# A change to a kernel

A Trainium2 kernel in raw Bass. Each change is traced through the code before it is run; then its result is given, and at the end why.

## The inputs

From the reference program:

~~~python
kernel_name = 'mk_flamingo_gated_d1_seqx_r4_f7a218'
~~~

The reference program's inputs, by name, type and shape:

~~~text
x: float32 [16, 112, 256]
ctx_1024: float32 [16, 375, 256]
mask_BxS2_bk0: bool [16, 375]
g_xattn: float32 [1]
g_ffn: float32 [1]
L0_xattn_ln_x_w: float32 [256]
L0_xattn_ln_x_b: float32 [256]
L0_xattn_ln_l_w: float32 [256]
L0_xattn_ln_l_b: float32 [256]
L0_xattn_Wq: float32 [256, 512]
L0_xattn_Wkv: float32 [256, 1024]
L0_xattn_q_scale: float32 [64]
L0_xattn_k_scale: float32 [64]
L0_xattn_Wo: float32 [512, 256]
L0_xattn_ln_o_w: float32 [256]
L0_xattn_ln_o_b: float32 [256]
L0_ffn_Wg: float32 [256, 8]
L0_ffn_W1: float32 [8, 256, 1024]
L0_ffn_b1: float32 [8, 1024]
L0_ffn_W2: float32 [8, 1024, 256]
L0_ffn_b2: float32 [8, 256]
~~~

## The kernel

This version passes the check below. Parts that the changes do not touch are left out, as marked.

~~~python
from contextlib import ExitStack
import concourse.bass as bass
from concourse import mybir
ALU = mybir.AluOpType
ACT = mybir.ActivationFunctionType
AX = mybir.AxisListType
F32 = mybir.dt.float32
F32R = mybir.dt.float32r
BF16 = mybir.dt.bfloat16
F16 = mybir.dt.float16
I32 = mybir.dt.int32
U32 = mybir.dt.uint32
U8 = mybir.dt.uint8
P = 128
# ... lines 15 to 22 left out
    def __init__(self, half, par, batches, steady=False):
        self.half, self.par, self.steady = half, par, steady
        self.s = s = 2 * half + par
        self.norm = steady or 0 <= s + 2 < batches
        self.project = steady or 0 <= s + 1 < batches
        self.heads = steady or 0 <= s < batches
        self.tail = steady or 0 <= s - 1 < batches
        self.gate = steady or 0 <= s - 2 < batches
    def at(self, k):
        return self.s + k, (self.par + k) % 2, self.half + (self.par + k) // 2
# ... lines 33 to 35 left out
):
    B, S, D = x.shape
    M = ctx_1024.shape[1]
    DH = q_scale.shape[0]
    INNER = Wq.shape[1]
    H = INNER // DH
    E, _, FF = W1.shape
    KD = D // P
    KI = INNER // P
# ... lines 45 to 47 left out
    KEYS = M + S
    KT = 4
    KR = (KEYS + KT - 1) // KT
    KP = KR * KT
# ... lines 52 to 55 left out
    TRIES = 3
    BITS = 16
# ... lines 58 to 75 stand in the diff
        return start + sum(len(t_present(Slot(s // 2, s % 2, B), bank)) for s in range(2, slot.s))
# ... lines 77 to 89 stand in the diff
            return
        eng.wait_ge(sem, count)
    def run_slots(eng, do):
        for slot in FIRST:
# ... lines 94 to 97 left out
        for slot in LAST:
            do(slot)
    with ExitStack() as stack:
        def sb(name, shape, dt=F32):
            return stack.enter_context(nc.sbuf_tensor(name, shape, dt))
        def ps(name, shape, dt=F32):
            return stack.enter_context(nc.psum_tensor(name, shape, dt))
        def sem(name):
            return stack.enter_context(nc.semaphore(name))
# ... lines 107 to 117 left out
        wg = sb("wg", [P, KD, E])
        gains = sb("gains", [P, 2])
        tanhs = sb("tanhs", [P, 2])
        qk = sb("qk", [P, 2])
# ... lines 122 to 128 stand in the diff
        carry = sb("carry", [S, P, 5], BF16)
        ids_i = sb("ids_i", [S, B * E], I32)
        tok_i = sb("tok_i", [S, B * E], I32)
# ... lines 132 to 135 left out
        wkv = sb("wkv", [P, 2, KD, 2 * INNER], F32R)
        wq = sb("wq", [P, 2, KD, INNER], F32R)
# ... lines 138 to 151 left out
        var_eps2 = sb("var_eps2", [P, 1])
        rstd2 = sb("rstd2", [P, 1])
# ... lines 154 to 165 stand in the diff
        qT = sb("qT", [P, 2, 2, KI, S], F32R)
        qT_low = sb("qT_low", [P, 2, KI, S], F32R)
        V = sb("V", [P, 2, KT, INNER])
        nm = sb("nm", [S, 2, KP])
# ... lines 170 to 176 left out
        oT = sb("oT", [P, 2, KI, S], F32R)
# ... lines 178 to 186 left out
        x2T = sb("x2T", [P, KD, S])
# ... lines 188 to 215 left out
        eqT = sb("eqT", [S, P], BF16)
        chosenT = sb("chosenT", [S, P], BF16)
# ... lines 218 to 223 stand in the diff
        idx = sb("idx", [S, 2, ST], I32)
        idx_y = sb("idx_y", [S, 2, ST], I32)
# ... lines 226 to 238 left out
        bankK = ps("bankK", [P, 512])
        bankV = ps("bankV", [P, 512])
# ... lines 241 to 245 left out
        small_in = sem("small_in")
# ... lines 247 to 249 left out
        x1_out = [sem("x1_out0"), sem("x1_out1")]
# ... lines 251 to 256 stand in the diff
        waited = sem("waited")
# ... lines 258 to 268 left out
        t_full, t_free = [sem("t_full0"), sem("t_full1")], [sem("t_free0"), sem("t_free1")]
        k_full, k_free = sem("k_full"), sem("k_free")
        kn_done = sem("kn_done")
        sq_done, ss_done, max_done, rn_done = sem("sq_done"), sem("ss_done"), sem("max_done"), sem("rn_done")
        v_full, v_free = sem("v_full"), sem("v_free")
        nm_done = sem("nm_done")
        s_full, neg_done, exp_done = sem("s_full"), sem("neg_done"), sem("exp_done")
        p_full, p_free = sem("p_full"), sem("p_free")
        pv_done = sem("pv_done")
# ... lines 278 to 299 left out
        w1_high, w1_low, w2_high, w2_low = sem("w1_high"), sem("w1_low"), sem("w2_high"), sem("w2_low")
# ... lines 301 to 307 stand in the diff
        wo_raw = raw2[:, KD * INNER:KD * INNER + KI * D].rearrange("p (k n) -> p k n", k=KI)
        SIDES = (slice(0, DH), slice(DH, P))
        def pieces(n, width, flat=False):
            if flat:
                return lambda bank: bank[:, 0:n * width]
            return lambda bank: bank[:, 0:n * width].rearrange("p (c k) -> p c k", c=n)
        def products(out, lhs, rhs, first, last):
            for n, (a, b) in enumerate(((0, 0), (0, 1), (1, 0))):
                mm = nc.tensor.matmul(out, lhs(a), rhs(b), start=first and n == 0, stop=last and n == 2)
            return mm
        @block.sync
        def _(sp):
            def load_raw(slot, k):
                b, par, n = slot.at(k)
                wait_for(sp, z0_done, b - 1)
                wait_for(sp, xn_done, b - 1)
                sp.dma_start(ctx_in[:, par, :, :], ctx_1024[b].rearrange("(p r) d -> p r d", r=R)).then_inc(raw_in[par], 16)
                sp.dma_start(x_in[:, par, :], x[b]).then_inc(raw_in[par], 16)
            def load_res(slot, k):
                b, par, n = slot.at(k)
                wait_for(sp, x1_done, b - 1)
                sp.dma_start(x_res[:, par, :], x[b]).then_inc(res_in[par], 16)
            for par in range(2):
                sp.sem_inc(x1_out[par], 16)
                sp.sem_inc(x2_out[par], 16)
            start = Slot(0, 0, B)
            load_raw(start, 0)
            for n, row in enumerate((ln_x_w, ln_x_b)):
                sp.dma_start(ctx_w[:, n, :], row.partition_broadcast(P)).then_inc(rows_in, 16)
            for n, row in enumerate((ln_l_w, ln_l_b)):
                sp.dma_start(lat_w[:, n, :], row.partition_broadcast(P)).then_inc(rows_in, 16)
            sp.dma_start(wkv_raw, Wkv.rearrange("(k p) n -> p k n", p=P)).then_inc(wkv_in, 16)
            load_raw(start, 1)
            sp.dma_start(wq_raw, Wq.rearrange("(k p) n -> p k n", p=P)).then_inc(wq_in, 16)
            for n, row in enumerate((ln_o_w, ln_o_b)):
                sp.dma_start(o_w[:, n, :], row.partition_broadcast(P)).then_inc(small_in, 16)
            for n, g in enumerate((g_xattn, g_ffn)):
                sp.dma_start(gains[:, n:n + 1], g.partition_broadcast(P)).then_inc(small_in, 16)
            for n, s_ in enumerate((q_scale, k_scale)):
                for half in range(P // DH):
                    sp.dma_start(qk[half * DH:(half + 1) * DH, n:n + 1], s_.rearrange("(p o) -> p o", o=1)).then_inc(qk_in, 16)
            sp.dma_start(mask8[:, :], mask.rearrange("b m -> (b m)").partition_broadcast(S)).then_inc(mask_in, 16)
# ... lines 350 to 356 stand in the diff
                    b, par, n = slot.at(-2)
                    wait_for(sp, x2_done, b + 1)
                    sp.dma_start(tokens.rearrange("(b t) d -> b t d", t=S)[b], x2[:, par, :]).then_inc(x2_out[par], 16)
                if slot.steady or 2 <= slot.s + 4 < B:
                    load_raw(slot, 4)
                if slot.tail:
                    b, par, n = slot.at(-1)
                    wait_for(sp, x1_done, b + 1)
                    sp.dma_start(out[b], x1[:, par, :]).then_inc(x1_out[par], 16)
# ... lines 366 to 369 left out
            sp.wait_ge(w_low, 3)
            sp.dma_start(raw1[:, :].rearrange("p (k n) -> p k n", k=KD), W1[0].rearrange("(k p) n -> p k n", p=P)).then_inc(w1_in, 16)
            sp.dma_start(raw2[:, :].rearrange("p (k n) -> p k n", k=KF), W2[0].rearrange("(k p) n -> p k n", p=P)).then_inc(w2_in, 16)
            with sp.Fori(LOOP[0], LOOP[1] - 1) as half:
                for par in range(2):
# ... lines 375 to 380 stand in the diff
                wait_for(sp, w2_low, e)
                sp.dma_start(raw2[:, :].rearrange("p (k n) -> p k n", k=KF), W2[e].rearrange("(k p) n -> p k n", p=P)).then_inc(w2_in, 16)
            with sp.Fori(1, E) as e:
                load_expert(e)
        @block.gpsimd
        def _(pool):
# ... lines 387 to 391 left out
            nc.gpsimd.iota(tok_i[:, :], [[0, B * E]], base=0, channel_multiplier=1).then_inc(iota_done, 1)
            pool.wait_ge(pool_set, 1)
            def do(slot):
# ... lines 395 to 409 left out
                def rnorms(m):
                    b, _, _ = slot.at(1)
                    rows = KR if m < KT else S
                    wait_for(pool, ss_done, 5 * b + m + 1)
                    settle(pool)
                    nc.gpsimd.tensor_scalar(ss_max[0:rows, m, :], ss[0:rows, m, :], L2_EPS ** 2, None, ALU.max).then_inc(max_done, 1)
                    wait_for(pool, max_done, 5 * b + m + 1)
                    nc.gpsimd.tensor_tensor(rnorm[0:rows, m, :], ss_max[0:rows, m, :], minus_half[0:rows, 0:H], ALU.pow).then_inc(rn_done, 1)
                def context_times():
# ... lines 419 to 427 stand in the diff
                    b, _, _ = slot.at(2)
                    wait_for(pool, zc_mul, b + 1)
                    b_row = ctx_w[0:CP, 1:2, :].to_broadcast([CP, R, D])
                    nc.gpsimd.tensor_tensor(z[0:CP, 0:R, :], z[0:CP, 0:R, :], b_row, ALU.add).then_inc(zc_done, 1)
                def latents_rstd():
                    b, _, _ = slot.at(2)
                    wait_for(pool, mv2_done, b + 1)
                    settle(pool)
                    nc.gpsimd.tensor_scalar(var_eps2[0:S, :], mean_var2[0:S, 1:2], LN_EPS, None, ALU.add).then_inc(eps2_done, 1)
                    wait_for(pool, eps2_done, b + 1)
                    nc.gpsimd.tensor_tensor(rstd2[0:S, :], var_eps2[0:S, :], minus_half[0:S, 0:1], ALU.pow).then_inc(rstd2_done, 1)
                def latents_affine():
                    b, _, _ = slot.at(2)
                    wait_for(pool, z0x_done, b + 1)
                    nc.gpsimd.tensor_tensor(z[0:S, R, :], z0[0:S, R, :], lat_w[0:S, 0, :], ALU.mult).then_inc(zl_mul, 1)
                    wait_for(pool, zl_mul, b + 1)
                    nc.gpsimd.tensor_tensor(z[0:S, R, :], z[0:S, R, :], lat_w[0:S, 1, :], ALU.add).then_inc(zl_done, 1)
                def output_rstd():
                    b, par, n = slot.at(-1)
                    wait_for(pool, wo_mv, b + 1)
                    settle(pool)
                    nc.gpsimd.tensor_scalar(ve_o[:, :], mv_o[:, 1:2], LN_EPS, None, ALU.add).then_inc(wo_eps, 1)
                    wait_for(pool, wo_eps, b + 1)
                    nc.gpsimd.tensor_tensor(rstd_o[:, :], ve_o[:, :], minus_half[0:S, 0:1], ALU.pow).then_inc(wo_rstd, 1)
                def residual():
# ... lines 453 to 458 left out
                    nc.gpsimd.tensor_tensor(x1[:, par, :], x1[:, par, :], o_w[0:S, 1, :], ALU.add).then_inc(yb_done, 1)
# ... lines 460 to 478 stand in the diff
                if slot.norm:
                    context_times()
                if slot.project:
# ... lines 482 to 497 stand in the diff
                wait_for(pool, ext_full, 2 * (e - 1))
# ... lines 499 to 564 left out
            for par in range(2):
                pool.wait_ge(y_out[par], 16 * ST * (E // 2))
        @block.scalar
        def _(act):
            act.wait_ge(wkv_in, 16)
            nc.scalar.activation(wkv[:, 0, :, :], wkv_raw, ACT.Copy).then_inc(w_high, 1)
            act.wait_ge(wq_in, 16)
            nc.scalar.activation(wq[:, 0, :, :], wq_raw, ACT.Copy).then_inc(w_high, 1)
            def small_products():
                act.wait_ge(small_in, 16 * N_SMALL)
                nc.scalar.activation(tanhs[:, :], gains[:, :], ACT.Tanh).then_inc(tanh_done, 1)
                act.wait_ge(wo_in, 16)
                nc.scalar.activation(wo[:, 0, :, :], wo_raw, ACT.Copy).then_inc(w_high, 1)
            def empty_t(slot, name, dst, cols):
                bank = t_bank_of(name)
                wait_for(act, t_full[bank], t_number(slot, name))
                nc.scalar.activation(dst, cols(bankT[bank]), ACT.Copy).then_inc(t_free[bank], 1)
            def high_t(slot, name, dst, cols, **kw):
                bank = t_bank_of(name)
                wait_for(act, t_full[bank], t_number(slot, name))
                nc.scalar.activation(dst, cols(bankT[bank]), ACT.Copy, **kw).then_inc(t_high, 1)
            def take_k(slot, m):
                b, _, _ = slot.at(1)
                rows = KR if m < KT else S
# ... lines 589 to 596 stand in the diff
                nc.scalar.activation(V[0:KR, par, t, :], bankV[0:KR, 0:INNER], ACT.Copy).then_inc(v_free, 1)
            def empty_k(slot, t):
                b, par, _ = slot.at(1)
                wait_for(act, t_full[t_bank_of(f"kT{t}")], t_number(slot, f"kT{t}"))
                for side, rows in enumerate(SIDES):
                    last = nc.scalar.activation(kT[rows, par, side, :, t * KR:(t + 1) * KR],
                                                pieces(KI, KR)(bankT[t_bank_of(f"kT{t}")])[rows], ACT.Copy)
                last.then_inc(t_high, 1)
            def empty_q(slot):
                b, par, _ = slot.at(1)
                wait_for(act, qk_done, 1)
                wait_for(act, t_full[t_bank_of("qT")], t_number(slot, "qT"))
                for side, rows in enumerate(SIDES):
                    last = nc.scalar.activation(qT[rows, par, side, :, :], pieces(KI, S)(bankT[t_bank_of("qT")])[rows],
                                                ACT.Copy, scale=qk_scale[rows, 0:1])
                last.then_inc(t_high, 1)
            def repeat_q(slot):
                b, par, _ = slot.at(1)
                wait_for(act, t_high, high_number(slot, "qT"))
                for side, rows in enumerate(SIDES):
                    last = nc.scalar.activation(qT[SIDES[1 - side], par, side, :, :],
                                                qT[rows, par, side, :, :].bitcast(F32), ACT.Copy)
                last.then_inc(q_twice, 1)
            def exp(slot, h):
                b, par, _ = slot.at(0)
                wait_for(act, neg_done, H * b + h + 1)
                wait_for(act, p_full, H * b + h - 1)
# ... lines 624 to 627 left out
            def empty_p(n, h):
                wait_for(act, p_full, n)
                wait_for(act, pv_done, n - 2)
                nc.scalar.activation(pT[0:KR, h % 2, :, :],
                                     bankP[0:KR, 0:KT * S].rearrange("p (t s) -> p t s", t=KT),
                                     ACT.Copy).then_inc(p_free, 1)
            def do(slot):
# ... lines 635 to 663 stand in the diff
                    if h == 0 and slot.tail:
                        empty_p(H * b, H - 1)
                    if h > 0 and slot.heads:
                        empty_p(H * b + h, h - 1)
# ... lines 668 to 688 stand in the diff
                act.wait_ge(t_free[bank], T_ALL[bank])
            nc.scalar.activation(sig[:, :], logits[:, :], ACT.Sigmoid).then_inc(sig_done, 1)
            def highs(e, par):
                wait_for(act, w1_in, 16 * (e + 1))
                wait_for(act, h_full, KF * (e - 1))
                nc.scalar.activation(w1[:, par, 0, :, :].rearrange("p k n -> p (k n)"), raw1[:, :], ACT.Copy).then_inc(w1_high, 1)
                wait_for(act, w2_in, 16 * (e + 1))
                wait_for(act, y_full, 2 * (e - 1))
                nc.scalar.activation(w2[:, par, 0, :, :].rearrange("p k n -> p (k n)"), raw2[:, :], ACT.Copy).then_inc(w2_high, 1)
            def high_ex(e):
                for kc in range(KD):
                    wait_for(act, ext_full, 2 * e + kc + 1)
                    nc.scalar.activation(exT[:, 0, kc, :], bankX[kc][:, 0:CAP], ACT.Copy).then_inc(ext_high, 1)
# ... lines 702 to 709 left out
            nc.scalar.activation(b1T[:, :], bankT[1][:, 0:E * KF], ACT.Copy).then_inc(b1_done, 1)
# ... lines 711 to 722 left out
        def _(dve):
            dve.wait_ge(iota_done, 1)
            nc.vector.tensor_scalar(ident[:, :], diff[:, :], float(P), None, ALU.is_equal)
# ... lines 726 to 732 stand in the diff
            n_steps = [1]
# ... lines 734 to 775 left out
            def norm_end(slot):
                b, _, _ = slot.at(2)
                wait_for(dve, rstd2_done, b + 1)
                wait_for(dve, zl_mul, b)
                nc.vector.tensor_scalar(z0[0:S, R, :], xn[:, :], mean_var2[0:S, 0:1], rstd2[0:S, :],
                                        ALU.subtract, ALU.mult).then_inc(z0x_done, 1)
            def sum_squares(slot, m):
                b, _, _ = slot.at(1)
                rows = KR if m < KT else S
                wait_for(dve, sq_done, 5 * b + m + 1)
                wait_for(dve, max_done, 5 * (b - 1) + m + 1)
                nc.vector.tensor_reduce(ss[0:rows, m, :], sq[0:rows, m % 2, :].rearrange("p (h d) -> p h d", h=H),
                                        AX.X, ALU.add).then_inc(ss_done, 1)
            def unit(slot, m):
# ... lines 790 to 796 stand in the diff
                        wait_for(dve, t_full[t_bank_of(f"kT{m - 2}")], t_number(slot, f"kT{m - 2}"))
                    dst = kn[0:rows, m % 2, :]
                else:
                    dst = qn[:, :]
                wait_for(dve, k_free, 5 * b + m + 1)
                nc.vector.tensor_tensor(dst.rearrange("p (h d) -> p h d", h=H), src, scale, ALU.mult).then_inc(kn_done, 1)
# ... lines 803 to 808 left out
            def negated(slot, h):
# ... lines 810 to 812 left out
                wait_for(dve, s_full, H * b + h + 1)
                wait_for(dve, exp_done, H * b + h - 1)
# ... lines 815 to 817 left out
            def divide(slot):
                b, par, _ = slot.at(-1)
                wait_for(dve, exp_done, H * (b + 1))
                nc.vector.reciprocal(rden[:, :], den[:, par, :]).then_inc(rden_done, 1)
                wait_for(dve, rden_done, b + 1)
                wait_for(dve, pv_done, H * (b + 1))
                if slot.s is not None and (slot.gate):
                    wait_for(dve, wo_full, b)
                nc.vector.tensor_tensor(on[:, :].rearrange("s (h d) -> s h d", h=H),
                                        bankO[0:S, 0:INNER].rearrange("s (h d) -> s h d", h=H),
                                        rden[:, :].unsqueeze(2).to_broadcast([S, H, DH]), ALU.mult).then_inc(on_done, 1)
            def out_stats(slot):
                b, _, _ = slot.at(-1)
                wait_for(dve, wo_full, b + 1)
                nc.vector.bn_stats(stat_o[:, :], bankV[0:S, 0:D]).then_inc(wo_stat, 1)
# ... lines 833 to 854 left out
            def low_t(slot, name, dst, cols, high):
                bank = t_bank_of(name)
# ... lines 857 to 863 stand in the diff
                bank = t_bank_of(f"kT{t}")
                wait_for(dve, t_high, high_number(slot, f"kT{t}"))
                for side, rows in enumerate(SIDES):
                    last = nc.vector.tensor_tensor(kT[SIDES[1 - side], par, side, :, cols], pieces(KI, KR)(bankT[bank])[rows],
                                                   kT[rows, par, side, :, cols].bitcast(F32), ALU.subtract)
                last.then_inc(t_free[bank], 1)
            def low_q(slot):
                b, par, _ = slot.at(1)
                bank = t_bank_of("qT")
                wait_for(dve, t_high, high_number(slot, "qT"))
                for side, rows in enumerate(SIDES):
                    last = nc.vector.scalar_tensor_tensor(
                        out=qT_low[rows, par, :, :], in0=pieces(KI, S)(bankT[bank])[rows], scalar=qk_scale[rows, 0:1],
                        in1=qT[rows, par, side, :, :].bitcast(F32), op0=ALU.mult, op1=ALU.subtract)
                last.then_inc(t_free[bank], 1)
            def low_o(slot):
                low_t(slot, "oT", oT[:, 1, :, :], pieces(KI, S), oT[:, 0, :, :])
            def low_weights(n, parts, raw):
                dve.wait_ge(w_high, n + 1)
                nc.vector.tensor_tensor(parts[:, 1, :, :], raw, parts[:, 0, :, :].bitcast(F32), ALU.subtract).then_inc(w_low, 1)
            def small_products():
                dve.wait_ge(tanh_done, 1)
                dve.wait_ge(small_in, 16 * N_SMALL)
                nc.vector.tensor_scalar(o_w[:, :, :], o_w[:, :, :], tanhs[:, 0:1], None, ALU.mult).then_inc(const_done, 1)
                dve.wait_ge(w_high, 3)
                nc.vector.tensor_tensor(wo[:, 1, :, :], wo_raw, wo[:, 0, :, :].bitcast(F32), ALU.subtract).then_inc(w_low, 1)
            def do(slot):
                if not slot.steady and slot.s == -1:
# ... lines 892 to 957 stand in the diff
            nc.vector.tensor_scalar(tied[:, :], logits[:, :], SIGMOID_ONE, 0.0, ALU.min, ALU.add).then_inc(tied_done, 1)
# ... lines 959 to 1057 left out
            def results(e, par, n):
# ... lines 1059 to 1061 left out
                for half in range(2):
                    wait_for(dve, y_full, 2 * e + half + 1)
                    nc.vector.tensor_tensor(y_b[:, 2 * half:2 * half + 2, :],
                                            bankY[half][0:S, 0:2 * D].rearrange("s (t d) -> s t d", t=2),
                                            b2_all[:, bass.ds(e, 1), :].to_broadcast([S, 2, D]), ALU.add).then_inc(y_free, 1)
# ... lines 1067 to 1071 left out
            def expert(e, par, n, more=2):
# ... lines 1073 to 1077 left out
                results(e, par, n)
                if more > 1:
# ... lines 1080 to 1085 stand in the diff
            for par in range(2):
                expert(par, par, 0)
            with dve.Fori(1, E // 2 - 1) as n:
# ... lines 1089 to 1094 left out
        def _(pe):
            pe.wait_ge(const_done, 1)
            def t_bank(slot, name):
                bank = t_bank_of(name)
                wait_for(pe, t_free[bank], t_number(slot, name) - 1)
                return bankT[bank], t_full[bank]
# ... lines 1101 to 1107 stand in the diff
                for r in range(R):
                    nc.tensor.transpose(bank[:, r * CP:(r + 1) * CP], z[0:CP, r, kc * P:(kc + 1) * P], ident[0:CP, 0:CP])
# ... lines 1110 to 1121 stand in the diff
                b, _, _ = slot.at(1)
# ... lines 1123 to 1129 stand in the diff
                b, _, _ = slot.at(1)
                if t != 2 or not slot.tail:
                    wait_for(pe, v_free, KT * b + t)
# ... lines 1133 to 1139 stand in the diff
                b, _, _ = slot.at(1)
                wait_for(pe, kn_done, 5 * b + t + 1)
                bank, full = t_bank(slot, f"kT{t}")
                for c in range(KI):
                    last = nc.tensor.transpose(bank[:, c * KR:(c + 1) * KR], kn[0:KR, t % 2, c * P:(c + 1) * P],
                                               ident[0:KR, 0:KR])
                last.then_inc(full, 1)
            def transpose_q(slot):
                b, _, _ = slot.at(1)
                wait_for(pe, kn_done, 5 * b + KT + 1)
                bank, full = t_bank(slot, "qT")
                for c in range(KI):
                    last = nc.tensor.transpose(bank[:, c * S:(c + 1) * S], qn[:, c * P:(c + 1) * P], ident[0:S, 0:S])
                last.then_inc(full, 1)
# ... lines 1154 to 1161 stand in the diff
                nc.tensor.matmul(bankS[0:S, h % 2, 0:KP], qT[:, par, side, h // 2, :], kT[:, par, side, h // 2, :],
                                 start=True, stop=False)
                nc.tensor.matmul(bankS[0:S, h % 2, 0:KP], qT_low[rows, par, h // 2, :], kT[rows, par, side, h // 2, :],
# ... lines 1165 to 1172 left out
            def attend(n, b, par, h):
                wait_for(pe, p_free, n)
                if h == 0:
                    wait_for(pe, on_done, b)
                    wait_for(pe, v_free, KT * (b + 1))
# ... lines 1178 to 1180 left out
                last.then_inc(pv_done, 1)
# ... lines 1182 to 1188 left out
            def project_out(slot):
# ... lines 1190 to 1192 left out
                if slot.project:
                    wait_for(pe, v_free, KT * (b + 2) + 2)
                else:
                    wait_for(pe, v_free, KT * B)
# ... lines 1197 to 1208 left out
            def gate_logits(slot):
                wait_for(pe, small_in, 16 * N_SMALL)
                t_taken(slot, "x2T")
                bank, full = t_bank(slot, "gate")
                for kc in range(KD):
                    last = nc.tensor.matmul(bank[0:S, 0:E], x2T[:, kc, :], wg[:, kc, :], start=(kc == 0), stop=(kc == KD - 1))
                last.then_inc(full, 1)
            def do(slot):
                for h in range(H):
# ... lines 1218 to 1242 stand in the diff
                    if h > 0 and slot.heads:
                        transpose_p(H * b + h, h - 1)
                    if h < 2 and slot.tail:
                        b1_, par1, _ = slot.at(-1)
                        attend(H * b - 1 + h, b1_, par1, H - 2 + h)
                    if h >= 2 and slot.heads:
                        attend(H * b + h - 1, b, par, h - 2)
# ... lines 1250 to 1270 stand in the diff
            run_slots(pe, do)
            pe.wait_ge(tied_done, 1)
# ... lines 1273 to 1288 left out
            nc.tensor.transpose(bankT[1][:, 0:E * KF], b1_rows[:, :], ident[0:E * KF, 0:E * KF]).then_inc(b1_full, 1)
            def find(e, par):
                wait_for(pe, carry_done, e + 1)
                wait_for(pe, gate_sum, 2 * e)
                for b in range(B):
                    if b % HOT == 0:
                        wait_for(pe, hot_done, e * (B // HOT) + b // HOT + 1)
# ... lines 1296 to 1317 left out
            def expert_out(e, par, n):
                wait_for(pe, w2_low, e + 1)
                for half in range(2):
                    wait_for(pe, y_free, 2 * (e - 1) + half + 1)
                    for t in range(2):
                        rows = (2 * half + t) * S
# ... lines 1324 to 1369 left out
~~~

## The check

Each version is built for the chip and then run in the instruction-level simulator with its race detector on. The run must end, and the outputs must be finite and agree with the reference within bounds. A version can fail by a data race, a semaphore race, a deadlock, NaN or inf, wrong values, a read of memory that it has not written, or a refusal by the build. The simulator fills memory that was never written with NaN and refuses most reads of bytes that still belong to an earlier tile.

## Change 1, to the kernel above

~~~diff
--- before.py
+++ after.py
@@ -58,18 +58,19 @@
     assert CP * R == M and ST * S == CAP and B * E == P and KEYS < 512
     tokens = nc.dram_tensor("tokens_scratch", [TOK, D], F32).ap()
     out_rows = out.rearrange("b t d -> (b t) d")
-    T_ORDER = ("xT0", "xT1", "x2T", "oT", "kT0", "gate", "kT1", "kT2", "kT3", "qT")
+    T_ORDER = ("kT0", "oT", "kT1", "kT2", "x2T", "kT3", "xT0", "gate", "qT", "xT1")
     def t_bank_of(name):
         return T_ORDER.index(name) % 2
     def t_present(slot, bank):
         return [n for n in T_ORDER[bank::2]
-                if (slot.tail if n == "oT" else slot.gate if n in ("x2T", "gate") else slot.project)]
+                if (slot.tail if n == "oT" else slot.gate if n in ("x2T", "gate")
+                    else slot.norm if n in ("xT0", "xT1") else slot.project)]
     FIRST = [Slot(-1, 0, B), Slot(-1, 1, B), Slot(0, 0, B), Slot(0, 1, B)]
     LOOP = (1, B // 2 - 1)
     LAST = [Slot(B // 2 - 1, 0, B), Slot(B // 2 - 1, 1, B), Slot(B // 2, 0, B), Slot(B // 2, 1, B)]
     def t_before(slot, bank):
         start = sum(len(t_present(s, bank)) for s in FIRST)
-        if slot.steady or 2 <= slot.s <= B - 1:
+        if slot.steady or 2 <= slot.s <= B - 2:
             return start + (slot.s - 2) * (len(T_ORDER) // 2)
         if slot.s < 2:
             return sum(len(t_present(s, bank)) for s in FIRST if s.s < slot.s)
@@ -77,13 +78,14 @@
     def t_number(slot, name):
         bank = t_bank_of(name)
         return t_before(slot, bank) + t_present(slot, bank).index(name) + 1
+    def highs_present(slot):
+        return [n for n in T_ORDER if n not in ("x2T", "gate") and n in t_present(slot, t_bank_of(n))]
     def high_number(slot, name):
-        names = [n for n in T_ORDER if n not in ("x2T", "gate") and n in t_present(slot, t_bank_of(n))]
-        if slot.steady or 1 <= slot.s <= B - 1:
-            before = 14 + (slot.s - 1) * 8
+        if slot.steady or 2 <= slot.s <= B - 2:
+            before = sum(len(highs_present(s)) for s in FIRST) + (slot.s - 2) * 8
         else:
-            before = 7 * (slot.s + 1) if slot.s < 1 else 14 + (B - 2) * 8 + (slot.s - B + 1)
-        return before + names.index(name) + 1
+            before = sum(len(highs_present(Slot(s // 2, s % 2, B))) for s in range(-2, slot.s))
+        return before + highs_present(slot).index(name) + 1
     T_ALL = [t_before(Slot(B // 2 + 1, 0, B), bank) for bank in range(2)]
     def wait_for(eng, sem, count):
         if isinstance(count, int) and count <= 0:
@@ -122,7 +124,6 @@
         qk_scale = sb("qk_scale", [P, 1])
         b1_rows = sb("b1_rows", [E * KF, P])
         b1T = sb("b1T", [P, E * KF])
-        b2_all = sb("b2_all", [S, E, D])
         logits = sb("logits", [S, B * E])
         x1 = sb("x1", [S, 2, D])
         x2 = sb("x2", [S, 2, D])
@@ -154,12 +155,12 @@
         z0 = sb("z0", [P, 4, D])
         xn = sb("xn", [S, D])
         z = sb("z", [P, 4, D])
-        xT = sb("xT", [P, 2, KD, KP], F32R)
+        xT = sb("xT", [P, 2, 2, KD, KP], F32R)
         sq = sb("sq", [P, 2, INNER])
         ss = sb("ss", [P, 5, H])
         ss_max = sb("ss_max", [P, 5, H])
         rnorm = sb("rnorm", [P, 5, H])
-        kraw = sb("kraw", [P, 3, INNER])
+        kraw = sb("kraw", [P, 2, INNER])
         kn = sb("kn", [P, 2, INNER])
         qn = sb("qn", [S, INNER])
         kT = sb("kT", [P, 2, 2, KI, KP], F32R)
@@ -218,6 +219,7 @@
         place = sb("place", [S, P])
         sig = sb("sig", [S, P])
         rest = sb("rest", [S, P])
+        b2_all = sb("b2_all", [S, E, D])
         onehot = sb("onehot", [S, B, CAP], BF16)
         carry_e = sb("carry_e", [S, 2, B, 5], BF16)
         idx_f = sb("idx_f", [S, ST])
@@ -251,6 +253,7 @@
         x2_out = [sem("x2_out0"), sem("x2_out1")]
         w1_in, w2_in = sem("w1_in"), sem("w2_in")
         rows_in = sem("rows_in")
+        b2_in = sem("b2_in")
         ex_in = [sem("ex_in0"), sem("ex_in1")]
         y_out = [sem("y_out0"), sem("y_out1")]
         iota_done = sem("iota_done")
@@ -301,7 +304,7 @@
         carry_done = sem("carry_done")
         y_full, y_free, y_done = sem("y_full"), sem("y_free"), sem("y_done")
         v_exp, gate_sum = sem("v_exp"), sem("gate_sum")
-        N_SMALL = 7
+        N_SMALL = 6
         block = stack.enter_context(nc.Block())
         wkv_raw = raw1[:, :].rearrange("p (k n) -> p k n", k=KD)
         wq_raw = raw2[:, 0:KD * INNER].rearrange("p (k n) -> p k n", k=KD)
@@ -350,7 +353,6 @@
             sp.dma_start(wo_raw, Wo.rearrange("(k p) n -> p k n", p=P)).then_inc(wo_in, 16)
             sp.dma_start(wg[:, :, :], Wg.rearrange("(k p) n -> p k n", p=P)).then_inc(small_in, 16)
             sp.dma_start(b1_rows[:, :], b1.rearrange("e (k p) -> (e k) p", p=P)).then_inc(small_in, 16)
-            sp.dma_start(b2_all[:, :, :], b2.partition_broadcast(S)).then_inc(small_in, 16)
             sp.dma_start(x_res[:, 0, :], x[0]).then_inc(res_in[0], 16)
             def do(slot):
                 if slot.gate:
@@ -375,6 +377,9 @@
                     do(Slot(half, par, B, steady=True))
             for slot in [Slot(B // 2 - 2, 0, B), Slot(B // 2 - 2, 1, B)] + LAST:
                 do(slot)
+            for bank in range(2):
+                sp.wait_ge(t_free[bank], T_ALL[bank])
+            sp.dma_start(b2_all[:, :, :], b2.partition_broadcast(S)).then_inc(b2_in, 16)
             def load_expert(e):
                 wait_for(sp, w1_low, e)
                 sp.dma_start(raw1[:, :].rearrange("p (k n) -> p k n", k=KD), W1[e].rearrange("(k p) n -> p k n", p=P)).then_inc(w1_in, 16)
@@ -419,9 +424,8 @@
                     b, _, _ = slot.at(2)
                     wait_for(pool, rows_in, 16 * 4)
                     wait_for(pool, z0_done, b + 1)
-                    if slot.project:
-                        for kc in range(KD):
-                            wait_for(pool, t_full[t_bank_of(f"xT{kc}")], t_number(slot, f"xT{kc}"))
+                    for bank in range(2):
+                        wait_for(pool, t_full[bank], t_before(slot, bank))
                     w_row = ctx_w[0:CP, 0:1, :].to_broadcast([CP, R, D])
                     nc.gpsimd.tensor_tensor(z[0:CP, 0:R, :], z0[0:CP, 0:R, :], w_row, ALU.mult).then_inc(zc_mul, 1)
                 def context_plus():
@@ -460,19 +464,6 @@
                     wait_for(pool, yb_done, b + 1)
                     wait_for(pool, res_in[par], 16 * (n + 1))
                     nc.gpsimd.tensor_tensor(x1[:, par, :], x1[:, par, :], x_res[:, par, :], ALU.add).then_inc(x1_done, 1)
-                if not slot.tail:
-                    if slot.project:
-                        for m in range(KT + 1):
-                            rnorms(m)
-                    if slot.norm:
-                        if not slot.project:
-                            latents_rstd()
-                        context_times()
-                        context_plus()
-                        if slot.project:
-                            latents_rstd()
-                        latents_affine()
-                    return
                 if slot.project:
                     rnorms(0)
                     rnorms(1)
@@ -482,16 +473,16 @@
                     rnorms(2)
                 if slot.norm:
                     context_plus()
+                    latents_rstd()
                 if slot.project:
                     rnorms(3)
                 if slot.norm:
-                    latents_rstd()
-                output_rstd()
+                    latents_affine()
                 if slot.project:
                     rnorms(4)
-                if slot.norm:
-                    latents_affine()
-                residual()
+                if slot.tail:
+                    output_rstd()
+                    residual()
             run_slots(pool, do)
             def gather(e, par, n):
                 wait_for(pool, idx_done, e + 1)
@@ -589,8 +580,8 @@
                 wait_for(act, k_full, 5 * b + m + 1)
                 wait_for(act, ss_done, 5 * b + (m - 1 if m else 0))
                 nc.scalar.activation(sq[0:rows, m % 2, :], bankK[0:rows, 0:INNER], ACT.Square).then_inc(sq_done, 1)
-                wait_for(act, kn_done, 5 * b + (m - 2 if m < 2 else m - 1 if m < KT else 0))
-                nc.scalar.activation(kraw[0:rows, m % 2 if m < KT else 2, :], bankK[0:rows, 0:INNER], ACT.Copy).then_inc(k_free, 1)
+                wait_for(act, kn_done, 5 * b + (m - 1 if m >= 2 else -m))
+                nc.scalar.activation(kraw[0:rows, m % 2, :], bankK[0:rows, 0:INNER], ACT.Copy).then_inc(k_free, 1)
             def empty_v(slot, t):
                 b, par, _ = slot.at(1)
                 wait_for(act, v_full, KT * b + t + 1)
@@ -635,29 +626,16 @@
                 for h in range(H):
                     if not slot.steady and slot.s == -1 and h == 1:
                         small_products()
-                    if h == 0 and slot.project:
-                        high_t(slot, "xT0", xT[:, 0, 0, 0:KEYS], pieces(1, KEYS, flat=True))
-                    if h == 3 and slot.gate:
+                    if h == 5 and slot.gate:
                         empty_t(slot, "x2T", x2T[:, :, :], pieces(KD, S))
-                    if slot.project:
-                        if h == 5:
-                            empty_k(slot, 2)
-                        if h == 6:
-                            empty_k(slot, 3)
-                        if h == 7:
-                            empty_q(slot)
+                    if h >= H - KD and slot.norm:
+                        kc = h - (H - KD)
+                        high_t(slot, f"xT{kc}", xT[:, slot.par, 0, kc, 0:KEYS], pieces(1, KEYS, flat=True))
                     if slot.heads:
                         exp(slot, h)
-                    if slot.project:
-                        if h == 2:
-                            take_k(slot, 1)
-                        if h == 3:
-                            take_k(slot, 2)
-                        if h == 4:
-                            take_k(slot, 3)
-                        if h == 5:
-                            take_k(slot, 4)
-                    if h == 4 and slot.gate:
+                    if slot.project and h < KT + 1:
+                        take_k(slot, h)
+                    if h == 6 and slot.gate:
                         b, _, _ = slot.at(-2)
                         empty_t(slot, "gate", logits[:, bass.ds(b * E, E)], lambda bank: bank[0:S, 0:E])
                     b, _, _ = slot.at(0)
@@ -668,21 +646,15 @@
                     if h == 3 and slot.tail:
                         high_t(slot, "oT", oT[:, 0, :, :], pieces(KI, S))
                     if slot.project:
-                        if h == 0:
-                            high_t(slot, "xT1", xT[:, 0, 1, 0:KEYS], pieces(1, KEYS, flat=True))
-                        if h == 1:
-                            take_k(slot, 0)
-                            empty_v(slot, 0)
-                        if h == 2:
-                            empty_v(slot, 1)
-                        if h == 3:
-                            empty_k(slot, 0)
-                        if h == 4:
-                            empty_k(slot, 1)
+                        if h < 2:
+                            empty_v(slot, h)
+                        if 2 <= h < 2 + KT:
+                            empty_k(slot, h - 2)
                         if h == 6:
+                            empty_q(slot)
+                            repeat_q(slot)
                             empty_v(slot, 2)
                         if h == 7:
-                            repeat_q(slot)
                             empty_v(slot, 3)
             run_slots(act, do)
             for bank in range(2):
@@ -726,7 +698,7 @@
             nc.vector.tensor_scalar(same[:, :], diff[:, :], E - 1, None, ALU.bitwise_and).then_inc(v_step, 1)
             nc.vector.memset(nm[:, :, M:KEYS], 0.0)
             nc.vector.memset(nm[:, :, KEYS:KP], MASKED)
-            nc.vector.memset(xT[:, :, :, KEYS:KP].bitcast(F32), 0.0)
+            nc.vector.memset(xT[:, :, :, :, KEYS:KP].bitcast(F32), 0.0)
             nc.vector.memset(ones_b[:, :], 1.0)
             nc.vector.tensor_scalar(upto[:, :], diff[:, :], float(P), None, ALU.is_ge)
             nc.vector.tensor_scalar(before_e[:, :], diff[:, :], float(P), None, ALU.is_gt).then_inc(const_done, 1)
@@ -790,7 +762,7 @@
                 b, _, _ = slot.at(1)
                 rows = KR if m < KT else S
                 wait_for(dve, rn_done, 5 * b + m + 1)
-                src = kraw[0:rows, m % 2 if m < KT else 2, :].rearrange("p (h d) -> p h d", h=H)
+                src = kraw[0:rows, m % 2, :].rearrange("p (h d) -> p h d", h=H)
                 scale = rnorm[0:rows, m, :].unsqueeze(2).to_broadcast([rows, H, DH])
                 if m < KT:
                     if m >= 2:
@@ -857,7 +829,8 @@
                 wait_for(dve, t_high, high_number(slot, name))
                 nc.vector.tensor_tensor(dst, cols(bankT[bank]), high.bitcast(F32), ALU.subtract).then_inc(t_free[bank], 1)
             def low_x(slot, kc):
-                low_t(slot, f"xT{kc}", xT[:, 1, kc, 0:KEYS], pieces(1, KEYS, flat=True), xT[:, 0, kc, 0:KEYS])
+                low_t(slot, f"xT{kc}", xT[:, slot.par, 1, kc, 0:KEYS], pieces(1, KEYS, flat=True),
+                      xT[:, slot.par, 0, kc, 0:KEYS])
             def low_k(slot, t):
                 b, par, _ = slot.at(1)
                 cols = slice(t * KR, (t + 1) * KR)
@@ -892,66 +865,75 @@
                     dve.wait_ge(qk_in, 16 * 4)
                     nc.vector.tensor_scalar(qk_scale[:, :], qk[:, 0:1], qk[:, 1:2], -SCALE, ALU.mult, ALU.mult).then_inc(qk_done, 1)
                 for h in range(H):
-                    if not slot.steady and slot.s == -1 and h == 1:
-                        small_products()
-                    if not slot.steady and slot.s == -2 and h == 4:
-                        low_weights(0, wkv, wkv_raw)
-                    if not slot.steady and slot.s == -2 and h == 7:
-                        low_weights(1, wq, wq_raw)
+                    if not slot.steady:
+                        if slot.s == -2 and h == 5:
+                            low_weights(0, wkv, wkv_raw)
+                        if slot.s == -1 and h == 1:
+                            small_products()
+                        if slot.s == -1 and h == 2:
+                            low_weights(1, wq, wq_raw)
                     if slot.heads:
                         negated(slot, h)
-                    if h == 0 and slot.project:
-                        low_x(slot, 0)
-                        low_x(slot, 1)
-                    if h == 1:
+                    if h == 0:
                         if slot.gate:
                             gate_stats(slot)
                         if slot.norm:
                             norm_begin(slot)
+                        if slot.project:
+                            sum_squares(slot, 0)
+                    if h == 1:
                         if slot.tail:
                             divide(slot)
                         if slot.project:
-                            sum_squares(slot, 0)
-                    if h == 2:
+                            sum_squares(slot, 1)
                         if slot.gate:
                             gate_norm(slot)
                         if slot.project:
-                            sum_squares(slot, 1)
                             unit(slot, 0)
+                    if h == 2:
+                        if slot.project:
+                            sum_squares(slot, 2)
                         if slot.norm:
                             norm_rows(slot)
+                        if slot.project:
+                            unit(slot, 1)
                     if h == 3:
                         if slot.project:
-                            unit(slot, 1)
-                            sum_squares(slot, 2)
+                            low_k(slot, 0)
+                            sum_squares(slot, 3)
                         if slot.tail:
                             low_o(slot)
-                        if slot.project:
-                            low_k(slot, 0)
                         if slot.norm:
                             norm_again(slot)
-                    if h == 4 and slot.project:
-                        sum_squares(slot, 3)
-                        unit(slot, 2)
-                        low_k(slot, 1)
+                        if slot.project:
+                            unit(slot, 2)
+                    if h == 4:
+                        if slot.project:
+                            low_k(slot, 1)
+                            sum_squares(slot, 4)
+                            unit(slot, 3)
+                        if slot.norm:
+                            norm_end(slot)
                     if h == 5:
+                        if slot.project:
+                            low_k(slot, 2)
                         if slot.tail:
                             out_stats(slot)
                         if slot.project:
-                            low_k(slot, 2)
-                            unit(slot, 3)
-                            sum_squares(slot, 4)
                             mask_row(slot)
+                            unit(slot, 4)
+                    if h == 6:
+                        if slot.project:
+                            low_k(slot, 3)
                         if slot.tail:
                             out_norm(slot)
-                    if h == 6:
+                        if slot.norm:
+                            low_x(slot, 0)
+                    if h == 7:
                         if slot.project:
-                            unit(slot, 4)
-                            low_k(slot, 3)
+                            low_q(slot)
                         if slot.norm:
-                            norm_end(slot)
-                    if h == 7 and slot.project:
-                        low_q(slot)
+                            low_x(slot, 1)
             run_slots(dve, do)
             for bank in range(2):
                 dve.wait_ge(t_free[bank], T_ALL[bank])
@@ -1080,6 +1062,7 @@
                     ids(e + 2, par, n + 1)
             hot(0, 0)
             ids(0, 0, 0)
+            dve.wait_ge(b2_in, 16)
             hot(1, 1)
             ids(1, 1, 0)
             lows_ex(0)
@@ -1101,7 +1084,7 @@
             def t_taken(slot, name):
                 wait_for(pe, t_free[t_bank_of(name)], t_number(slot, name))
             def transpose_x(slot, kc):
-                b, _, _ = slot.at(1)
+                b, _, _ = slot.at(2)
                 wait_for(pe, zc_done, b + 1)
                 wait_for(pe, zl_done, b + 1)
                 bank, full = t_bank(slot, f"xT{kc}")
@@ -1110,12 +1093,13 @@
                 nc.tensor.transpose(bank[:, M:KEYS], z[0:S, R, kc * P:(kc + 1) * P], ident[0:S, 0:S]).then_inc(full, 1)
             def keys(slot, t):
                 b, _, _ = slot.at(1)
-                for kc in range(KD):
-                    t_taken(slot, f"xT{kc}")
+                if t == 0:
+                    for bank in range(2):
+                        wait_for(pe, t_free[bank], t_before(slot, bank))
                 wait_for(pe, w_low, 1)
                 wait_for(pe, k_free, 5 * b + t)
                 for kc in range(KD):
-                    last = products(bankK[0:KR, 0:INNER], lambda a: xT[:, a, kc, t * KR:(t + 1) * KR],
+                    last = products(bankK[0:KR, 0:INNER], lambda a: xT[:, 1 - slot.par, a, kc, t * KR:(t + 1) * KR],
                                     lambda a: wkv[:, a, kc, 0:INNER], kc == 0, kc == KD - 1)
                 last.then_inc(k_full, 1)
             def queries(slot):
@@ -1123,7 +1107,7 @@
                 wait_for(pe, w_low, 2)
                 wait_for(pe, k_free, 5 * b + KT)
                 for kc in range(KD):
-                    last = products(bankK[0:S, 0:INNER], lambda a: xT[:, a, kc, M:KEYS], lambda a: wq[:, a, kc, :],
+                    last = products(bankK[0:S, 0:INNER], lambda a: xT[:, 1 - slot.par, a, kc, M:KEYS], lambda a: wq[:, a, kc, :],
                                     kc == 0, kc == KD - 1)
                 last.then_inc(k_full, 1)
             def values(slot, t):
@@ -1133,7 +1117,7 @@
                 else:
                     wait_for(pe, wo_free, b - 1)
                 for kc in range(KD):
-                    last = products(bankV[0:KR, 0:INNER], lambda a: xT[:, a, kc, t * KR:(t + 1) * KR],
+                    last = products(bankV[0:KR, 0:INNER], lambda a: xT[:, 1 - slot.par, a, kc, t * KR:(t + 1) * KR],
                                     lambda a: wkv[:, a, kc, INNER:], kc == 0, kc == KD - 1)
                 last.then_inc(v_full, 1)
             def transpose_k(slot, t):
@@ -1154,8 +1138,9 @@
             def scores(slot, h):
                 b, par, _ = slot.at(0)
                 if h == 0:
-                    for bank in range(2):
-                        wait_for(pe, t_free[bank], t_before(slot, bank))
+                    wait_for(pe, t_free[t_bank_of("qT")], t_before(slot, t_bank_of("qT")))
+                    xT1 = 1 if slot.steady or slot.s + 1 < B else 0
+                    wait_for(pe, t_free[t_bank_of("xT1")], t_before(slot, t_bank_of("xT1")) - xT1)
                     wait_for(pe, q_twice, b + 1)
                 wait_for(pe, neg_done, H * b + h - 1)
                 side, rows = h % 2, SIDES[h % 2]
@@ -1218,25 +1203,16 @@
                     b, par, _ = slot.at(0)
                     if slot.heads:
                         scores(slot, h)
-                    if slot.project and h == 0:
-                        transpose_x(slot, 0)
-                    if h == 3 and slot.gate:
+                    if h == 5 and slot.gate:
                         transpose_x2(slot)
+                    if h >= H - KD and slot.norm:
+                        transpose_x(slot, h - (H - KD))
                     if slot.project:
-                        if h == 2:
-                            keys(slot, 1)
-                        if h == 3:
-                            keys(slot, 2)
-                        if h == 4:
-                            keys(slot, 3)
-                        if h == 5:
-                            transpose_k(slot, 2)
+                        if h < KT:
+                            keys(slot, h)
+                        if h == KT:
                             queries(slot)
-                        if h == 6:
-                            transpose_k(slot, 3)
-                        if h == 7:
-                            transpose_q(slot)
-                    if h == 4 and slot.gate:
+                    if h == 6 and slot.gate:
                         gate_logits(slot)
                     if h == 0 and slot.tail:
                         transpose_p(H * b, H - 1)
@@ -1250,21 +1226,15 @@
                     if h == 3 and slot.tail:
                         transpose_o(slot)
                     if slot.project:
-                        if h == 0:
-                            transpose_x(slot, 1)
-                        if h == 1:
-                            keys(slot, 0)
-                            values(slot, 0)
-                        if h == 2:
-                            values(slot, 1)
-                        if h == 3:
-                            transpose_k(slot, 0)
-                        if h == 4:
-                            transpose_k(slot, 1)
+                        if h < 2:
+                            values(slot, h)
+                        if 2 <= h < 2 + KT:
+                            transpose_k(slot, h - 2)
                     if h == 4 and slot.tail:
                         project_out(slot)
                     if slot.project:
                         if h == 6:
+                            transpose_q(slot)
                             values(slot, 2)
                         if h == 7:
                             values(slot, 3)
~~~

### Trace

1. Hunks, in order.
- T_ORDER permuted, with xT0/xT1 keyed on `slot.norm`; t_before's closed range now ends at B-2.
- `highs_present` is added and high_number recounted.
- b2_all moves later in the allocations. xT gains a parity dimension. kraw goes from 3 to 2 buffers.
- Semaphore b2_in is new, N_SMALL goes 7 to 6, and the b2 load moves after the last slot on SP.
- Pool: context_times waits on t_full, and the slot order is merged into one path.
- ACT: take_k's kn_done wait, kraw index and slot order change (empty_v(0), empty_v(1) now at h 0, 1).
- DVE: the xT memset, kraw index, low_x indices, slot order and b2_in wait change.
- PE: transpose_x moves one slot earlier (at(2)). keys/queries/values read `xT[:, 1 - slot.par]`. The scores wait and slot order change (values(0), values(1) at h 0, 1).

2. Does the transpose numbering match program order? The calls use h up to 7, with H = 8 and KD = 2 matching xT0/xT1. PE issues kT0 (h2), oT, kT1 (h3), kT2 (h4), x2T, kT3 (h5), xT0, gate, qT (h6), xT1 (h7). That is T_ORDER. Bank 0 holds kT0, kT1, x2T, xT0, qT; bank 1 holds oT, kT2, kT3, gate, xT1. ACT empties in the same order, and DVE frees per bank in the same order (low_k0, low_k1, low_x0, low_q; low_o, low_k2, low_k3, low_x1).
Counts: slot -2 gives one per bank, a full slot (2..B-3) gives 5 per bank and 8 highs, so `(slot.s - 2) * 8` holds up to B-2. Outside that range the sum is explicit. The numbering closes.

3. Is xT ordered? Slot s writes xT[par] for batch s+2 at h6 and h7; slot s+1 reads `1 - slot.par`, the same half. keys(0) waits `t_free[bank]` up to `t_before(slot, bank)`, which includes low_x0 and low_x1 of the slot before. The next write of that half is in slot s+2 behind t_full of its xT transposes, issued after values(3) of slot s+1; the Trainium skill's TensorE page says matmuls start and complete in program order. Closed. In scores, bank 1 is waited to `t_before - xT1`; xT1 is last in its bank and present in the prior slot exactly when s+1 < B, so kT2 and kT3 are covered.

4. Are two kraw buffers enough? m=0 rewrites kraw[0], last read by unit(4): count 5b. m=1 rewrites kraw[1], last read by unit(3): 5b-1. m=2, 3, 4 wait 5b+1, 5b+2, 5b+3, which are units 0, 1, 2. `-m` and `m - 1` give these numbers. Closed.

5. Does the pool order deadlock? rnorms(0), rnorms(1), context_times (z0_done, norm_rows at DVE h2), rnorms(2), context_plus, latents_rstd (norm_again, h3), rnorms(3) for unit(3) at h4, latents_affine (norm_end, h4), rnorms(4) for unit(4) at h5, output_rstd (out_stats, h5), residual. Each wait named here is on DVE work placed before DVE needs the later pool result. At h6, PE transpose_q waits for low_x0, whose high is first in ACT's h6; values(2) waits wo_free from out_norm, ahead of low_x0 on DVE. No cycle shows.

6. Does `wait_for(pe, w_low, 2)` in queries still mean wq? Increments now go wkv (slot -2, h5), wo (small_products, slot -1, h1), wq (slot -1, h2). A count of 2 is wo's. Another path exists: queries waits k_free 4 at b=0, take_k(3) waits kn_done 2, and unit(1) sits after the wq subtraction on DVE. The Vector page gives DVE a strict FIFO, with a start gap that it says is not a visibility fence. That leaves a weak dependency, far in time, which may or may not count.

7. b2: N_SMALL counts o_w 2, gains 2, wg, b1_rows = 6, matching. The load comes after T_ALL on both banks, and DVE waits b2_in 16 before the first expert. Whether the moved b2_all overlays earlier buffers lies in left-out lines. The space total cannot be formed.

8. V: who reads the half that empty_v overwrites? In slot s, empty_v uses `slot.at(1)`, parity (par+1)%2; the tail attends use `slot.at(-1)`, parity (par-1)%2. These are equal, so batch s+1 takes over batch s-1's half. Tail attends are `attend(H * b - 1 + h, b1_, par1, H - 2 + h)` for h = 0 and 1, so head 7 of batch s-1 is attended at h=1.
Before the change values(0) stood at h=1, below that attend; v_full therefore followed all reads of the old V. Now `if h < 2: values(slot, h)` puts values(0) at the end of h=0, after head 6 only.

9. Run slot s=1 (project and tail both true). PE h=0: scores(0), keys(0), transpose_p(8, 7), attend(7, head 6), values(0) for batch 2 with v_full to 9. PE h=1: scores(1), keys(1), transpose_p(9, 0), attend(8, head 7), which needs V half 0 of batch 0.
ACT h=0: exp(0), take_k(0), empty_p(8, 7), then empty_v(0): `wait_for(act, v_full, KT * b + t + 1)`, 9, then `V[0:KR, par, t, :]` with par 0 and t 0, all INNER columns, head 7's included.

10. Does something else hold that ACT write back? empty_p(8, 7) waits p_full 8 and pv_done 6, while head 7 of batch 0 makes pv_done 8. take_k(0) waits k_full, ss_done and kn_done. None follows attend(8). In the other direction, attend(8) waits p_free 8, given by empty_p before empty_v(0). keys(1) waits k_free from take_k(0), also earlier. The printed waits put neither access behind the other; transpose_p's own waits are left out. ACT is free to write as soon as values(0) ends, while PE still has scores, keys(1) and a transpose before head 7's matmuls. The overview page of the Trainium skill says engines run in parallel, ordered only by semaphores, so queue position on PE does not protect this.

11. attend's matmul lines (1178 to 1180) are left out. Its par argument and its `v_free, KT * (b + 1)` wait show that it reads the V half for its batch. values(1) comes after attend(8), so only tile 0 is exposed. The same pattern repeats in every slot having both tail and project.

12. Ranking: the unordered V[:, par, 0] write against head 7's read, first met in slot 1, stands on any schedule. Wrong values would follow if it ran on, but the race detector meets the pair first. The w_low count of step 6 is a lesser doubt that a DVE chain probably covers. The forecast is a data race on V.

Verdict before the run: it fails with a data race (chance of passing: 5 in 100).

### Result

The version failed with a data race.

~~~text
RaceCondition: Single-core race (core 0)
WRITE(V) without proper synchronization with prior op READ(V) which is PE instruction #275, but this WRITE is only synchronized with PE instructions through #262.
Prior Instruction I-4374 :  PE Matmult wait:S[p_free]>=8 out=[dt.float32@bankO_set+448:[[512, 112], [1, 64]]] in=[dt.float32@V_set+448:[[4096, 122], [1, 64]], dt.float32@pT_set+448:[[896, 122], [1, 112]]] start_tensor_calc=True stop_tensor_calc=False tile_size=(128, 128) tile_position=(0, 0) 
Current Instruction I-1109 : ACT Activation wait:S[v_full]>=9 out=[dt.float32@V_set:[[4096, 122], [1, 512]]] in=[dt.float32@bankV_set:[[512, 122], [1, 512]], 0, 1, 0] func=ActivationFunctionType.Copy  update:S[v_free]++1
~~~

## Trying a fix

Steps 8 to 10 already found this fault. PE instruction #275 is head 7's matmul behind `p_free` 8; I-1109 is ACT's copy into tile 0 of V behind `v_full` 9, ordered only through PE #262. The repair here supplies `pv_done` 8 to ACT. Step 6's stale `w_low` count is mended too.

~~~diff
--- before.py
+++ after.py
@@ -585,4 +585,6 @@
             def empty_v(slot, t):
                 b, par, _ = slot.at(1)
+                if t == 0:
+                    wait_for(act, pv_done, H * (b - 1))
                 wait_for(act, v_full, KT * b + t + 1)
                 nc.scalar.activation(V[0:KR, par, t, :], bankV[0:KR, 0:INNER], ACT.Copy).then_inc(v_free, 1)
@@ -1105,5 +1107,5 @@
             def queries(slot):
                 b, _, _ = slot.at(1)
-                wait_for(pe, w_low, 2)
+                wait_for(pe, w_low, 3)
                 wait_for(pe, k_free, 5 * b + KT)
                 for kc in range(KD):
~~~

For batch b, `H * (b - 1)` counts every head of batch b - 2, the half's last reader. Before that attend PE needs `k_free` and `p_free` from `take_k` and `empty_p`, both ahead of `empty_v` on ACT, so no cycle shows. The third `w_low` comes at DVE h 2, before `queries`. Left-out waits and the memory under the moved `b2_all` could still hide a second fault, so a pass is likely but not sure. Chance of passing: 77 in 100.

The patched version passed the check.

The pass confirms that `pv_done` orders the V write and that its wait deadlocks nothing here; the patched version was not run on a chip. It cures the fault. It gives up the overlap of `empty_v(slot, 0)` with head 7's attend: ACT's later work queues behind that wait. Moving `values(slot, 0)` back below the attend at h = 1 would be another place. The `w_low` hunk was not run alone, so its need is unproven.

## Why change 1 failed

The rule that decides the case is that engines are ordered only by semaphores; it stands on the overview page of the Trainium skill. In the passing kernel before the change, `values(slot, 0)` stood at h = 1 below the attend of head 7, so `v_full` covered that read too. The change issues it at h = 0, above that attend, and no other wait holds ACT back. On a chip, ACT may overwrite V before head 7 reads it.

The trace in hindsight. The forecast was right. Steps 8 to 10 decided it and hold. Step 11 rested on left-out matmul lines; the message confirms the read.

Step 6 credits the Vector page with DVE's strict FIFO; that rule stands on the skill's TensorE and PSUM pages. Step 5 read the wait on `wo_free` from printed lines, but that `out_norm` gives it rests on left-out ones, and step 7 left b2_all's overlay open; the patched version passed with both as they are. Step 12's "Wrong values would follow if it ran on" was not run.

Step 6's w_low doubt was fair: a count of 2 was wo's. The patched version waits for 3, which is wq's, so its pass does not say whether the old count would have passed.

To carry over. When a producer or the copy that empties it moves to an earlier place, check which reader of the overwritten memory used to be issued before the producer, and whether any semaphore still orders the write after that read.
